# A change to a kernel

A Trainium2 kernel in raw Bass. Each change is traced through the code before it is run; then its result is given, and at the end why.

## The inputs

From the reference program:

~~~python
kernel_name = 'mk_adj_resnorm_d2_adj_r2_a6fed8'
_drawn_inputs = setup_inputs
def setup_inputs(seed: int=0):
    np.random.seed(seed)
    _w = jnp.asarray
    def _rec_inputs():
        import jax
        import jax.numpy as jnp
        _gk = jax.random.key(seed)
        x = -0.0005207 + 1.001 * jax.random.normal(jax.random.fold_in(_gk, 1), (4096, 128), jnp.float32)
        _a = jax.random.bernoulli(jax.random.fold_in(_gk, 2), 0.000976562, (4096, 4096))
        _a = jnp.logical_or(_a, jnp.swapaxes(_a, -1, -2))
        _a = jnp.logical_or(_a, jnp.eye(4096, dtype=bool))
        adj = _a.astype(jnp.int32)
        return (x, adj)
    x, adj = _rec_inputs()
    def _L0_gnn_setup():
        import jax, jax.numpy as jnp
        import numpy as np
        N = 4096
        D_IN = 128
        D_HID = 128
        D_OUT = 128
        key = jax.random.key(seed)
        k_x, k_a, k_q, k_k, k_v = jax.random.split(key, 5)
        X = jax.random.normal(k_x, (N, D_IN), dtype=jnp.float32)
        A = jax.random.randint(k_a, (N, N), 0, 2, dtype=jnp.int32)
        A = A * (1 - jnp.eye(N, dtype=jnp.int32))
        Wq = jax.random.normal(k_q, (D_IN, D_HID), dtype=jnp.float32) / 10.0
        Wk = jax.random.normal(k_k, (D_IN, D_HID), dtype=jnp.float32) / 10.0
        Wv = jax.random.normal(k_v, (D_IN, D_OUT), dtype=jnp.float32) / 10.0
        return {'X': X, 'A': A, 'Wq': Wq, 'Wk': Wk, 'Wv': Wv}
    _L0_gnn_all = _L0_gnn_setup()
    _L0_gnn_in = {k: v for k, v in _L0_gnn_all.items() if k in ('Wq', 'Wk', 'Wv')}
    del _L0_gnn_all
    def _L1_gnn_setup():
        import jax, jax.numpy as jnp
        import numpy as np
        N = 4096
        D_IN = 128
        D_OUT = 128
        NEG_INF = -9000000000000000.0
        key = jax.random.key(seed)
        k1, k2, k3, k4 = jax.random.split(key, 4)
        node_features = jax.random.normal(k1, (N, D_IN), dtype=jnp.float32)
        adjacency_matrix = jax.random.randint(k2, (N, N), 0, 2, dtype=jnp.int32)
        W = jax.random.normal(k3, (D_OUT, D_IN), dtype=jnp.float32) / np.sqrt(D_IN)
        b_W = jnp.zeros((D_OUT,), dtype=jnp.float32)
        a_vec = jax.random.normal(k4, (2 * D_OUT,), dtype=jnp.float32) / np.sqrt(2 * D_OUT)
        b_a = jnp.zeros((1,), dtype=jnp.float32)
        return {'node_features': node_features, 'adjacency_matrix': adjacency_matrix, 'W': W, 'b_W': b_W, 'a_vec': a_vec, 'b_a': b_a}
    _L1_gnn_all = _L1_gnn_setup()
    _L1_gnn_in = {k: v for k, v in _L1_gnn_all.items() if k in ('W', 'b_W', 'a_vec', 'b_a')}
    del _L1_gnn_all
    return {'x': x, 'adj': adj, 'L0_gnn_Wq': _L0_gnn_in['Wq'], 'L0_gnn_Wk': _L0_gnn_in['Wk'], 'L0_gnn_Wv': _L0_gnn_in['Wv'], 'L1_gnn_W': _L1_gnn_in['W'], 'L1_gnn_b_W': _L1_gnn_in['b_W'], 'L1_gnn_a_vec': _L1_gnn_in['a_vec'], 'L1_gnn_b_a': _L1_gnn_in['b_a']}
def setup_inputs(seed=0):
    import zlib
    import numpy as np
    out = dict(_drawn_inputs(seed))
    spreads = {'L1_gnn_b_W': (0.0, 0.1)}
    factors = {}
    for name, (base, spread) in spreads.items():
        noise = np.random.default_rng([zlib.crc32(name.encode()), seed]).standard_normal(out[name].shape)
        drawn = base * np.exp(spread * noise) if base else spread * noise
        out[name] = jnp.asarray(drawn.astype(out[name].dtype))
    for name, factor in factors.items():
        out[name] = (out[name] * factor).astype(out[name].dtype)
    return out
~~~

## The kernel

This version passes the check below. Parts that the changes do not touch are left out, as marked.

~~~python
from contextlib import ExitStack
import numpy as np
import concourse.bass as bass
from concourse import mybir
F32 = mybir.dt.float32
# ... lines 6 to 11 stand in the diff
P = 128
EPS = 1e-5
SLOPE = 0.2
MAX_EXP = 13.5
# ... lines 16 to 21 left out
def graph_layers(nc, x, adj, Wq, Wk, Wv, W, b, a_vec, b_a, out, force_general=False):
    N, D = x.shape
    assert D == P and N == 4096
    T = N // P
    Q = 4
    QUADS = T // Q
    G = 4
# ... lines 29 to 34 stand in the diff
    PW = 512
    CHUNKS = N // CW
    PARTS = 4
    LOADS = PARTS * CHUNKS * G
    SLOTS = 8
    NA = 3
    NE = 8
# ... lines 42 to 48 stand in the diff
    NEXT_HALF = 3
    U_READY, CENTRE_READY, BB_READY, M0_READY, CS_READY = 3, 5, 7, 8, 9
    DEN_READY, ROWS_READY, W2_READY = 10, 12, 13
    DIAG_AT = 40
# ... lines 53 to 62 left out
    with ExitStack() as ctx:
# ... lines 64 to 67 left out
        banks = ctx.enter_context(nc.psum_tensor("banks", [P, 8, 512], F32))
        bank = [banks[:, i, :] for i in range(8)]
        def wide(i):
            return banks[:, i:i + 2, :].rearrange("p b c -> p (b c)")
        def quad(i):
            return banks[:, i:i + 2, :].rearrange("p b (h c) -> p (b h) c", h=2)
        ps_acc = [[bank[0], bank[1]], [bank[2], bank[3]]]
        ps_y0 = [quad(0), quad(2)] + [quad(2)] * (QUADS - 2)
        ps_xt = [bank[7], bank[4], bank[6]] + [bank[7]] * (QUADS - 3)
        ps_at = [bank[4 + i][:, :].bitcast(F16) for i in range(NA)]
# ... lines 78 to 84 stand in the diff
        ps_w2 = bank[7]
        ident = sb("ident", [P, P])
        ident16 = sb("ident16", [P, P], F16)
# ... lines 88 to 101 left out
        a16 = a8[:, :, :, :].rearrange("p k r n -> p (k r n)").bitcast(F16).rearrange(
            "p (k r i w e) -> p k r i w e", k=2, r=TG, i=2, e=2)
        e_sb = sb("e_sb", [P, NE, GW])
        e_half = e_sb[:, :, :].rearrange("p k n -> p (k n)").bitcast(F16).rearrange(
            "p (k n h) -> p k n h", k=NE, h=2)
        x_sb = sb("x_sb", [P, T, D])
        xhat_st = sb("xhat_st", [P, T, D + 2])
        xhat, st_cols = xhat_st[:, :, 0:D], xhat_st[:, :, D:D + 2]
        feat = sb("feat", [P, 2, Q, D])
# ... lines 111 to 116 stand in the diff
        out_sb = sb("out_sb", [P, TG, D])
        junk = sb("junk", [P, 2, Q, D])
        last_row = sb("last_row", [P, P])
        less_last = sb("less_last", [P, P])
# ... lines 121 to 138 left out
        v_exp = sb("v_exp", [P, T])
        cr_exp = sb("cr_exp", [P, 2, T])
        cr_word = sb("cr_word", [P, 2, T])
        cr_half = cr_word[:, :, :].rearrange("p k t -> p (k t)").bitcast(F16).rearrange(
# ... lines 143 to 145 left out
        frv = sb("frv", [P, T])
        frstd = sb("frstd", [P, 2, Q])
        diag = sb("diag", [P, T], I32)
        ext = sb("ext", [P, 4])
        checks = sb("checks", [P, T + 4])
# ... lines 151 to 157 left out
        x_loaded = [sem(f"x_loaded{i}") for i in range(QUADS)]
# ... lines 159 to 182 left out
        r_ready = sem("r_ready")
# ... lines 184 to 189 left out
        mm_done = sem("mm_done")
        acc_copied = sem("acc_copied")
        half_done = sem("half_done")
        fin_mm = sem("fin_mm")
        rden_ready = sem("rden_ready")
        y_ready = sem("y_ready")
# ... lines 196 to 210 left out
        def group_at(slot, offset):
            g, rest = divmod(slot - offset, U)
            return g - 1 if rest == 0 and 1 <= g < G else None
        def quad_tiles(i):
            return slice(Q * i, Q * (i + 1))
# ... lines 216 to 220 left out
        s_col = sb("s_col", [P, T])
# ... lines 222 to 246 left out
        KEPT = [4 * QUADS, 7 * QUADS]
# ... lines 248 to 253 left out
        def tensor_general(pe):
# ... lines 255 to 259 left out
            def turned(src):
                for i in range(QUADS):
                    for q in range(Q):
                        ins = nc.tensor.transpose(bank[0][:, q * P:(q + 1) * P], src[:, Q * i + q, :],
                                                  ident[:, :])
                    product(ins)
            def by_rows(w):
                for i in range(QUADS):
                    product(nc.tensor.matmul(bank[0][:, :], w[:, :], xhat_t[:, i * QW:(i + 1) * QW],
                                             start=True, stop=True))
            def by_cols(w, bias_row):
                for i in range(QUADS):
                    for q in range(Q):
                        t = Q * i + q
                        dst = bank[0][:, q * P:(q + 1) * P]
                        ins = nc.tensor.matmul(dst, xhat_t[:, t * P:(t + 1) * P], w[:, :], start=True,
# ... lines 276 to 279 left out
            def tiles(n):
                with pe.Fori(0, T) as t:
# ... lines 282 to 293 left out
                    pe.wait_ge(g_pt_kept[n], QUADS * (t + 1))
                    for j in range(T):
                        ins = nc.tensor.matmul(bank[0][:, 0:D], p_t[:, j * P:(j + 1) * P], values[:, j, :],
                                               start=(j == 0), stop=(j == T - 1))
# ... lines 298 to 310 left out
            for t in range(T):
                ins = nc.tensor.matmul(bank[1][:, t:t + 1], xhat_t[:, t * P:(t + 1) * P], u[:, 0:1],
# ... lines 313 to 315 left out
        def scalar_general(act):
            with if_general(act):
                kept = [0]
                def keep(dst):
                    kept[0] += 1
                    act.wait_ge(g_made, kept[0])
                    nc.scalar.copy(dst, bank[0][:, :]).then_inc(g_kept, 1)
                def keep_all(dst):
                    for i in range(QUADS):
                        keep(dst(i))
                def cols(buf):
# ... lines 327 to 329 left out
                def tiles(n):
                    with act.Fori(0, T) as t:
# ... lines 332 to 335 left out
                        for c in range(QUADS):
                            act.wait_ge(g_pt[n], QUADS * t + c + 1)
                            nc.scalar.copy(p_t[:, c * QW:(c + 1) * QW], bank[c][:, :]).then_inc(g_pt_kept[n], 1)
# ... lines 339 to 342 left out
                keep_all(cols(xhat_t))
                keep_all(cols(q_t))
                keep_all(cols(k_t))
# ... lines 346 to 348 left out
                keep_all(cols(xhat_t))
                keep_all(cols(k_t))
                keep_all(by_tile(values))
                tiles(1)
        def sync_general(sp):
            with if_general(sp):
                for q in range(2):
                    sp.wait_ge(stored[q], 16 * G)
# ... lines 357 to 361 left out
            for q in range(2):
                sp.wait_ge(stored[q], 16 * G)
        def gpsimd_general(pool):
            with if_general(pool):
                for n in range(2):
                    with pool.Fori(0, T) as t:
# ... lines 368 to 370 left out
        def vector_general(dve):
            with if_general(dve):
                def tiles(n):
                    dve.wait_ge(g_kept, KEPT[n])
                    with dve.Fori(0, T) as t:
# ... lines 376 to 380 left out
                        if n == 0:
# ... lines 382 to 386 left out
                            step(nc.vector.tensor_tensor(own, own, ident[:, :], ALU.add))
                            step(nc.vector.tensor_scalar(mask, mask, -1.0, -1.0, ALU.add, ALU.max))
                            step(nc.vector.tensor_scalar(mask, mask, 1.0, FLT_MAX, ALU.min, ALU.mult))
                            for c in range(QUADS):
                                dve.wait_ge(g_prod[n], QUADS * t + c + 1)
                                cc = slice(c * QW, (c + 1) * QW)
                                step(nc.vector.tensor_tensor(scores_row[:, cc], bank[c][:, :], mask[:, cc],
                                                             ALU.add))
                        else:
                            step(nc.vector.tensor_copy(s_cur[:, :], s_col[:, bass.ds(t, 1)]))
                            step(nc.vector.tensor_scalar(scores_row, k_t, s_cur[:, :], None, ALU.add))
# ... lines 398 to 402 left out
                            step(nc.vector.tensor_scalar(mask, mask, -1.0, NEG, ALU.add, ALU.mult))
                            step(nc.vector.tensor_tensor(scores_row, scores_row, mask, ALU.add))
                        step(nc.vector.reduce_max(neg_max[:, :], scores_row, AX))
                        step(nc.vector.tensor_scalar(neg_max[:, :], neg_max[:, :], -1.0, None, ALU.mult))
                        step(nc.vector.tensor_scalar(scores_row, scores_row, neg_max[:, :], -FLT_MAX, ALU.add,
# ... lines 408 to 411 left out
                        step(nc.vector.tensor_scalar(yg, bank[0][:, 0:D], rden[:, 0, 0:1], None, ALU.mult))
                        x_in = x_sb if n == 0 else xhat
                        step(nc.vector.tensor_tensor(y[:, 0:1, :], y[:, 0:1, :], x_in[:, bass.ds(t, 1), :],
                                                     ALU.add))
# ... lines 416 to 420 left out
                        step(nc.vector.tensor_scalar(frv[:, 0:1], ss[:, 0, 0:1], 1.0 / D, EPS, ALU.mult, ALU.add))
                        assert done[0] == VARIED[n]
                        dve.wait_ge(g_rstd[n], t + 1)
                        dst = xhat[:, bass.ds(t, 1), :] if n == 0 else out_sb[:, 0:1, :]
                        step(nc.vector.tensor_scalar(dst, y[:, 0:1, :], frstd[:, 0, 0:1], None, ALU.mult))
# ... lines 426 to 430 left out
                nc.vector.tensor_scalar(s_col[:, :], bank[1][:, 0:T], cs[:, 0:1], None,
                                        ALU.add).then_inc(g_small, 1)
                dve.wait_ge(g_small, 2)
                tiles(1)
        with nc.Block() as block:
            @block.sync
            def _(sp):
                def load_x(i):
                    sp.dma_start(x_sb[:, quad_tiles(i), :], x_t[:, i, :, :]).then_inc(x_loaded[i], 16)
                def load(m):
                    n, part = divmod(m, PARTS)
                    g, c = divmod(n, CHUNKS)
                    k, h = divmod(part, 2)
                    col = c * CW + k * PW
                    if m >= SLOTS:
                        sp.wait_ge(codes_ready, m - SLOTS + 1)
                    sp.dma_start(a_parts[:, m % SLOTS, :, :],
                                 adj_t[:, 2 * g + h, :, col:col + PW]).then_inc(a_loaded[m % SLOTS], 16)
                def store(g, q):
                    if 2 * g + q < 2 * G - 1:
                        sp.wait_ge(out_ready, 2 * g + q + 1)
                    else:
                        sp.wait_ge(out_scaled, 2)
# ... lines 454 to 461 stand in the diff
                load(2)
                load(3)
                for i in range(4, QUADS):
                    load_x(i)
                for m in range(4, SLOTS):
                    load(m)
                for m in range(SLOTS, LOADS):
                    load(m)
# ... lines 470 to 474 left out
                for g in range(G - 2, G):
# ... lines 476 to 479 left out
            def _(pool):
# ... lines 481 to 499 left out
                def biases():
                    pool.wait_ge(norm_ready, 1)
                    nc.gpsimd.tensor_scalar(bias[:, 2:3], norm_u[:, :], D ** 0.5, cs[:, 0:1],
                                            ALU.mult, ALU.add).then_inc(bias_ready, 1)
                    nc.gpsimd.tensor_scalar(bias[:, 0:1], norm_u[:, :], (1 - SLOPE) * D ** 0.5, None,
                                            ALU.mult).then_inc(bias_ready, 1)
                    nc.gpsimd.tensor_scalar(bias[:, 1:2], norm_u[:, :], -0.5 * D ** 0.5, float(np.log(V_SCALE)),
                                            ALU.mult, ALU.add).then_inc(bias_ready, 1)
# ... lines 508 to 510 left out
                def root(i):
                    if i >= 2:
# ... lines 513 to 515 left out
                        nc.gpsimd.tensor_scalar(rv[:, i % 2, :], mean_var[:, i % 2, :, 1], EPS, None,
                                                ALU.add).then_inc(rv_ready, 1)
                    pool.wait_ge(rv_ready, i + 1)
                    nc.gpsimd.tensor_tensor(rstd[:, i % 2, :], rv[:, i % 2, :],
                                            minus_half[:, :].broadcast_to([P, Q]), ALU.pow).then_inc(rstd_ready, 1)
                def divide(i):
                    pool.wait_ge(rstd_ready, i + 1)
                    nc.gpsimd.tensor_tensor(xhat_st[:, quad_tiles(i), :], xhat_st[:, quad_tiles(i), :],
                                            rstd[:, i % 2, :].unsqueeze(2).broadcast_to([P, Q, D + 2]),
                                            ALU.mult).then_inc(xhat_later, 1)
                def words(i):
                    ts = quad_tiles(i)
                    pool.wait_ge(exps_ready, 3 * i + 3)
                    nc.gpsimd.tensor_scalar(cr_half[:, :, ts, 1], cr_exp[:, :, ts], BELOW, None,
                                            ALU.mult).then_inc(words_ready, 1)
                    pool.wait_ge(words_ready, 2 * i + 1)
                    nc.gpsimd.tensor_tensor(cr_half[:, :, ts, 0], cr_exp[:, :, ts], cr_half[:, :, ts, 1],
                                            ALU.subtract).then_inc(words_ready, 1)
                def features(i, half=None):
                    ts, rs = quad_tiles(i), slice(0, Q)
                    made, kept = feat_ready, parts_ready
                    if half is not None:
                        ts, rs = slice(Q // 2 * half, Q // 2 * (half + 1)), slice(Q // 2 * half, Q // 2 * (half + 1))
                    if half == 0:
                        made, kept = feat_half, parts_half
                    f = feat[:, i % 2, rs, :]
                    n = rs.stop - rs.start
                    pool.wait_ge(exps_ready, 3 * i + 1)
                    wait_xhat(pool, i)
                    if i >= 2:
                        pool.wait_ge(parts_ready, 2 * (i - 1))
                    nc.gpsimd.tensor_tensor(f[:, :, 0:D - 1], xhat[:, ts, 0:D - 1],
                                            v_exp[:, ts].unsqueeze(2).broadcast_to([P, n, D - 1]),
                                            ALU.mult).then_inc(made, 1)
                    nc.gpsimd.tensor_copy(f[:, :, D - 1], v_exp[:, ts]).then_inc(made, 1)
                    pool.wait_ge(made, 2 * i + 2)
                    nc.gpsimd.tensor_copy(fh[:, ts, :], f).then_inc(kept, 1)
                    pool.wait_ge(kept, 2 * i + 1)
                    nc.gpsimd.tensor_tensor(fl[:, ts, :], f, fh[:, ts, :], ALU.subtract).then_inc(kept, 1)
                def finish(g, q):
                    n = 2 * g + q
                    if n < 2 * G - 1:
# ... lines 558 to 562 left out
                    nc.gpsimd.tensor_tensor(frstd[:, q, :], frv[:, Q * n:Q * (n + 1)],
                                            minus_half[:, :].broadcast_to([P, Q]), ALU.pow).then_inc(frstd_ready, 1)
                    if n == 2 * G - 1:
                        return
                    pool.wait_ge(frstd_ready, n + 1)
                    if g >= 1:
                        pool.wait_ge(stored[q], 16 * g)
                    nc.gpsimd.tensor_tensor(out_sb[:, quad_tiles(q), :], y[:, quad_tiles(q), :],
                                            frstd[:, q, :].unsqueeze(2).broadcast_to([P, Q, D]),
# ... lines 572 to 579 stand in the diff
                    root(i)
                    divide(i)
                words(2)
                root(4)
                divide(4)
                features(2)
                words(3)
                root(5)
                divide(5)
                words(4)
                features(3)
                for i in (6, 7):
                    root(i)
                    divide(i)
                    words(i - 1)
                    features(i - 2)
                words(7)
                features(6)
                features(7)
                for g in range(G):
# ... lines 600 to 603 left out
            def _(act):
# ... lines 605 to 609 left out
                def copy_xt(i):
                    act.wait_ge(xt_ready, i + 1)
                    if i >= 4:
                        act.wait_ge(y0_ready, i - 3)
                    nc.scalar.copy(x_tr[:, i % 4, :], ps_xt[i][:, :]).then_inc(xt_copied, 1)
                def keep(i):
                    act.wait_ge(y0_ready, i + 1)
                    nc.scalar.copy(xhat_st[:, quad_tiles(i), :], ps_y0[i][:, :, 0:D + 2]).then_inc(y0_kept, 1)
# ... lines 618 to 630 left out
                                         scale=1 - SLOPE).then_inc(exps_ready, 1)
                    nc.scalar.activation(exp_c, st_cols[:, ts, 1], ACT.Exp, bias=bias[:, 0:1],
                                         scale=SLOPE - 1).then_inc(exps_ready, 1)
                def rows(g, h, src):
# ... lines 635 to 641 stand in the diff
                    act.wait_ge(a_loaded[m % SLOTS], 16 * (m // SLOTS + 1))
                    if n >= 2:
                        act.wait_ge(at_ready, 4 * (n - 2) + 2 * (k + 1))
                    nc.scalar.activation(a8[:, n % 2, Q * h:Q * (h + 1), k * PW:(k + 1) * PW],
# ... lines 646 to 648 left out
                def copy_acc(g, h):
                    act.wait_ge(mm_done, 2 * U * (g + 1))
                    if g >= 1:
                        act.wait_ge(fin_mm, 2 * g)
                    nc.scalar.copy(acc_t[:, h * HW:(h + 1) * HW], ps_acc[g % 2][h][:, :]).then_inc(acc_copied, 1)
                def squares(g, q):
                    act.wait_ge(y_ready, 2 * g + q + 1)
                    if g >= 1:
                        act.wait_ge(frv_ready, 2 * g + q - 1)
                    for r in range(Q):
                        ins = nc.scalar.activation(junk[:, q, r, :], y[:, Q * q + r, :], ACT.Square,
# ... lines 660 to 668 stand in the diff
                copy_xt(2)
                codes(1)
                rows(0, 1, ps_row2)
                copy_xt(3)
# ... lines 673 to 675 left out
                for slot in range(S):
                    if 4 <= slot + 4 < QUADS:
                        copy_xt(slot + 4)
                    if 3 <= slot + 3 < QUADS:
# ... lines 680 to 684 left out
                    for h in range(2):
                        if slot % U == R_AT[h] and slot // U + 1 < G:
                            rows(slot // U + 1, h, ps_row)
# ... lines 688 to 690 left out
                    for q in range(2):
                        if (g := group_at(slot, SQUARE_AT + NEXT_HALF * q)) is not None:
                            squares(g, q)
                g = G - 1
# ... lines 695 to 705 stand in the diff
                    nc.scalar.activation(junk[:, 1, r, :], y[:, Q + r, :], ACT.Square,
                                         accum_out=ss[:, 1, r:r + 1]).then_inc(ss_ready, 1)
                act.wait_ge(frstd_ready, 2 * G)
# ... lines 709 to 715 left out
            def _(dve):
# ... lines 717 to 722 left out
                step(nc.vector.tensor_copy(ident16[:, :], ident[:, :]))
                step(nc.vector.tensor_tensor(less_last[:, :], ident[:, :], last_row[:, :], ALU.add))
# ... lines 725 to 728 left out
                nc.vector.tensor_tensor(m0_t[:, :], ps_m0[:, 0:D], ident[:, :], ALU.add).then_inc(vec_const, 1)
# ... lines 730 to 734 left out
                nc.vector.scalar_tensor_tensor(out=bb[:, 0:1], in0=acol[:, 0:1], scalar=acol[:, 1:2], in1=bcol[:, :],
                                               op0=ALU.add, op1=ALU.mult).then_inc(vec_const, 1)
# ... lines 737 to 756 left out
                def stats(i):
# ... lines 758 to 766 left out
                    nc.vector.scalar_tensor_tensor(out=moments[:, 0, :], in0=bn[:, :, 2], scalar=D * EPS,
                                                   in1=bn[:, :, 5], op0=ALU.add, op1=ALU.add).then_inc(moments_ready, 1)
# ... lines 769 to 771 left out
                    nc.vector.scalar_tensor_tensor(out=rv[:, i % 2, :], in0=moments[:, 0, :], scalar=1.0 / D,
                                                   in1=moments[:, 1, :], op0=ALU.mult,
                                                   op1=ALU.add).then_inc(rv_ready, 1)
# ... lines 775 to 790 left out
                def divide(i, cols):
                    ins = nc.vector.tensor_tensor(xhat_st[:, quad_tiles(i), cols], ps_y0[i][:, :, cols],
                                                  rstd[:, i % 2, :].unsqueeze(2).broadcast_to(
                                                      [P, Q, cols.stop - cols.start]), ALU.mult)
                    if cols.start == D:
# ... lines 796 to 798 left out
                def words(i):
                    ts = quad_tiles(i)
                    dve.wait_ge(exps_ready, 3 * i + 3)
                    nc.vector.tensor_scalar(cr_half[:, :, ts, 1], ps_exp[i], BELOW, None,
                                            ALU.mult).then_inc(words_ready, 1)
                    dve.wait_ge(words_ready, 2 * i + 1)
                    nc.vector.tensor_tensor(cr_half[:, :, ts, 0], ps_exp[i], cr_half[:, :, ts, 1],
                                            ALU.subtract).then_inc(words_ready, 1)
                def edges(s, b):
                    g, t = divmod(s, U)
                    k = 2 * s + b
                    if b == 0:
                        dve.wait_ge(at_ready, s + 1)
                        if t == 0:
                            dve.wait_ge(r_ready, 2 * (g + 1))
                        if g == 0 and t % 2 == 0:
                            dve.wait_ge(words_ready, t + 2)
                    if k >= NE:
                        dve.wait_ge(mm_done, k - NE + 1)
                    nc.vector.scalar_tensor_tensor(out=e_sb[:, k % NE, :], in0=R[:, g % 2, :],
                                                   scalar=cr_word[:, 0, 2 * t + b:2 * t + b + 1],
                                                   in1=ps_code[s % NA][:, :, b], op0=ALU.max,
                                                   op1=ALU.mult).then_inc(p_ready, 1)
                def half_edges(s, b, h):
# ... lines 823 to 825 left out
                    dve.wait_ge(r_ready, h + 1)
                    cols = slice(h * HW, (h + 1) * HW)
                    nc.vector.scalar_tensor_tensor(out=e_sb[:, k, cols], in0=R[:, 0, cols], scalar=cr_word[:, 0, k:k + 1],
                                                   in1=ps_code[s][:, cols, b], op0=ALU.max,
                                                   op1=ALU.mult).then_inc(p_half if h == 0 else p_ready, 1)
                def divisors(g, q, ps):
                    dve.wait_ge(fin_mm, 2 * g + q + 1)
                    nc.vector.reciprocal(rden[:, q, :], ps[:, :, D]).then_inc(rden_ready, 1)
                def residuals(g, q, ps, rs):
# ... lines 835 to 839 left out
                    for r in rs:
                        ins = nc.vector.scalar_tensor_tensor(out=y[:, Q * q + r, :], in0=ps[:, r, 0:D],
                                                             scalar=rden[:, q, r:r + 1],
                                                             in1=xhat[:, Q * n + r, :], op0=ALU.mult, op1=ALU.add)
                    if rs[-1] == Q - 1:
                        ins.then_inc(y_ready, 1)
                def variances(g, q):
                    n = 2 * g + q
                    dve.wait_ge(ss_ready, n + 1)
                    nc.vector.tensor_scalar(frv[:, Q * n:Q * (n + 1)], ss[:, q, :], 1.0 / D, EPS, ALU.mult,
                                            ALU.add).then_inc(frv_ready, 1)
                scores, inner = slice(D, D + 2), slice(0, D)
                stats(0)
                stats(1)
# ... lines 854 to 862 stand in the diff
                divide(1, inner)
                half_edges(1, 0, 0)
                half_edges(1, 1, 0)
# ... lines 866 to 870 left out
                for slot in range(2, S):
                    for b in range(2):
                        if slot + 1 < QUADS:
# ... lines 874 to 876 left out
                        for q in range(2):
                            at = FIN_AT + NEXT_HALF * q
                            if b == 0 and (g := group_at(slot, at)) is not None:
                                divisors(g, q, quad(2 * (g % 2)))
                            if b == 1 and (g := group_at(slot, at)) is not None:
                                residuals(g, q, quad(2 * (g % 2)), (0, 1))
                            if b == 0 and (g := group_at(slot, at + 1)) is not None:
                                residuals(g, q, quad(2 * (g % 2)), (2, 3))
# ... lines 885 to 887 left out
                g = G - 1
                variances_left = [(h, q) for h in range(G - 1) for q in range(2)
                                  if U * (h + 1) + VARY_AT + NEXT_HALF * q >= S]
# ... lines 891 to 900 left out
                nc.vector.tensor_tensor(ext[:, 1:2], ext[:, 1:2], bias[:, 2:3], ALU.add).then_inc(verdict, 1)
                nc.vector.scalar_tensor_tensor(out=ext[:, 2:3], in0=norm_u[:, :], scalar=-0.5 * D ** 0.5,
                                               in1=ext[:, 2:3], op0=ALU.mult, op1=ALU.add).then_inc(verdict, 1)
                nc.vector.tensor_scalar(checks[:, T + 3:T + 4], ext[:, 3:4], 1.0, None, ALU.is_ge).then_inc(verdict, 1)
                dve.wait_ge(verdict, 8)
                for c, most in ((0, MAX_EXP), (1, MAX_EXP), (2, MAX_F)):
                    nc.vector.tensor_scalar(checks[:, T + c:T + c + 1], ext[:, c:c + 1], most, None,
                                            ALU.is_le).then_inc(verdict, 1)
                divisors(g, 0, quad(0))
                residuals(g, 0, quad(0), (0, 1, 2, 3))
                variances(g, 0)
                ps = quad(4)
                for k in range(2):
                    dve.wait_ge(fin_mm, 2 * g + 2 + k)
# ... lines 915 to 920 stand in the diff
                                                       op1=ALU.add).then_inc(y_last, 1)
                for r in (2, 3):
                    dve.wait_ge(y_last, r + 1)
                    ins = nc.vector.bn_stats(bn[:, r, :], y[:, Q + r, :])
                ins.then_inc(bn_ready, 1)
                dve.wait_ge(ss_ready, 2 * G + 1)
                nc.vector.tensor_scalar(frv[:, T - Q:T - 2], ss[:, 1, 0:2], 1.0 / D, EPS, ALU.mult,
                                        ALU.add).then_inc(frv_last, 1)
                dve.wait_ge(bn_ready, QUADS + 1)
                nc.vector.scalar_tensor_tensor(out=moments[:, 0, 2:4], in0=bn[:, 2:4, 2], scalar=D * EPS,
                                               in1=bn[:, 2:4, 5], op0=ALU.add, op1=ALU.add).then_inc(moments_ready, 1)
# ... lines 932 to 934 left out
                nc.vector.scalar_tensor_tensor(out=frv[:, T - 2:T], in0=moments[:, 0, 2:4], scalar=1.0 / D,
                                               in1=moments[:, 1, 2:4], op0=ALU.mult, op1=ALU.add).then_inc(frv_last, 1)
                dve.wait_ge(frv_last, 2)
                nc.vector.tensor_scalar(checks[:, 0:T], frv[:, :], FLT_MAX, None, ALU.is_le).then_inc(verdict, 1)
                dve.wait_ge(verdict, 12)
                nc.vector.reduce_sum(held[:, :], checks[:, :], AX).then_inc(verdict, 1)
                dve.wait_ge(frstd_ready, 2 * G)
                dve.wait_ge(stored[1], 16 * g)
                nc.vector.tensor_tensor(out_sb[:, Q + 2:2 * Q, :], y[:, Q + 2:2 * Q, :],
                                        frstd[:, 1, 2:4].unsqueeze(2).broadcast_to([P, 2, D]),
                                        ALU.mult).then_inc(out_scaled, 1)
                dve.wait_ge(verdict_pe, 1)
                total = float((T + 4) * P)
                if force_general:
                    total += 1.0
                nc.vector.tensor_scalar(flag[:, :], ps_row[0:1, 0:1], total, None, ALU.not_equal).then_inc(verdict, 1)
                vector_general(dve)
            @block.tensor
            def _(pe):
                pe.wait_ge(consts_ready, 11)
                def x_turned(i):
                    pe.wait_ge(x_loaded[i], 16)
                    if i == 3:
                        pe.wait_ge(r_ready, 1)
# ... lines 959 to 963 left out
                def layer0(i):
                    pe.wait_ge(xt_copied, i + 1)
                    if i == 0:
                        pe.wait_ge(vec_const, M0_READY)
                    elif i == 1:
                        pe.wait_ge(vec_const, CS_READY)
                    elif i == 2:
                        pe.wait_ge(xhat_ready, 2)
                    elif i > 2:
                        pe.wait_ge(y0_kept, i - 2)
                    for q in range(Q):
                        ins = nc.tensor.matmul(ps_y0[i][:, q, 0:D + 2], x_tr[:, i % 4, q * P:(q + 1) * P],
                                               m0c_um[:, :], start=True, stop=True)
                    ins.then_inc(y0_ready, 1)
                def spread(g, h, dst):
# ... lines 979 to 981 left out
                    elif g > 0:
                        pe.wait_ge(r_ready, 2 * g + h)
                    elif h > 0:
# ... lines 985 to 990 stand in the diff
                def weights(n):
                    if n == 0:
                        pe.wait_ge(avec_loaded, 16)
                        pe.wait_ge(w_loaded, 16)
                        nc.tensor.matmul(ps_u[:, 0:2], w_nat[:, :], acol[:, :], start=True,
                                         stop=True).then_inc(pe_const, 1)
                        pe.wait_ge(wv_loaded, 16)
                        nc.tensor.transpose(ps_m0[:, 0:D], wv[:, :], ident[:, :]).then_inc(pe_const, 1)
                        pe.wait_ge(vec_const, U_READY)
                        nc.tensor.matmul(ps_u[:, 2:4], centre, u[:, :], start=True, stop=True).then_inc(pe_const, 1)
                    else:
                        pe.wait_ge(vec_const, CENTRE_READY)
                        nc.tensor.matmul(ps_m0[:, 0:D + 2], m0_t[:, :], centre_u[:, :], start=True,
                                         stop=True).then_inc(pe_const, 1)
                        pe.wait_ge(vec_const, BB_READY)
                        pe.wait_ge(biases_loaded, 16 * 2)
                        nc.tensor.matmul(ps_cs[:, 0:2], ones[:, :], bb[:, :], start=True, stop=False,
                                         skip_group_check=True)
                        nc.tensor.matmul(ps_cs[:, 0:1], ones[0:1, :], ba[:, :], start=False, stop=True,
                                         skip_group_check=True).then_inc(pe_const, 1)
                def weights2(n):
                    if n == 0:
                        pe.wait_ge(xt_copied, QUADS)
# ... lines 1014 to 1021 left out
                def turn(s):
                    n, c = divmod(s, 4)
                    if c % 2 == 0:
                        pe.wait_ge(codes_ready, PARTS * n + c + 2)
                    if s == 2:
                        pe.wait_ge(r_ready, 2)
                    if s >= NA:
                        pe.wait_ge(p_ready, 2 * (s - NA + 1))
                    for r in range(TG):
                        ins = nc.tensor.transpose(ps_at[s % NA][:, r * P:(r + 1) * P],
                                                  a16[:, n % 2, r, c // 2, :, c % 2], ident16[:, :])
                    ins.then_inc(at_ready, 1)
                def half_turn(s, h):
                    pe.wait_ge(codes_ready, h + 1)
                    for r in range(Q * h, Q * (h + 1)):
                        ins = nc.tensor.transpose(ps_at[s][:, r * P:(r + 1) * P], a16[:, 0, r, 0, :, s], ident16[:, :])
                    ins.then_inc(at_half if h == 0 else at_ready, 1)
                def half_sums(s, h):
                    if h == 0:
                        if s == 0:
                            pe.wait_ge(xhat_ready, 1)
                            pe.wait_ge(parts_half, 2)
                        else:
# ... lines 1045 to 1051 stand in the diff
                    g, t = divmod(s, U)
                    if t == 0:
                        if g == 1:
                            pe.wait_ge(y0_kept, QUADS - 2)
                        else:
                            pe.wait_ge(y_ready, 2 * (g - 1))
                    if g == 0 and t % 2 == 0:
# ... lines 1059 to 1073 stand in the diff
                    if q == 0:
                        pe.wait_ge(acc_copied, 2 * g + 2)
# ... lines 1076 to 1081 stand in the diff
                        ins = nc.tensor.matmul(ps[:, r, 0:D + 1], acc_t[:, c:c + P], w2c_den[:, :], start=True,
                                               stop=True)
                    return ins
                def last_sums():
                    units = range(S - HALVED, S)
# ... lines 1087 to 1105 stand in the diff
                pe.wait_ge(vec_const, 1)
# ... lines 1107 to 1116 stand in the diff
                x_turned(2)
                keep_busy(ps_row, 8)
                spread(0, 0, ps_row)
                pe.wait_ge(xhat_ready, 1)
                keep_busy(bank[1], 10)
# ... lines 1122 to 1127 left out
                layer0(2)
                half_sums(0, 1)
                layer0(3)
# ... lines 1131 to 1133 left out
                layer0(4)
                x_turned(5)
                turn(3)
                for slot in range(2, S):
                    if slot in W2_AT:
                        weights2(W2_AT.index(slot))
                    for h in range(2):
                        if slot % U == SPREAD_AT[h] and slot // U + 1 < G:
                            spread(slot // U + 1, h, ps_row)
# ... lines 1143 to 1149 stand in the diff
                    if slot + 3 < QUADS:
# ... lines 1151 to 1159 stand in the diff
                pe.br("pe_tail")
                nc.switch_bb("pe_general", parent=before)
                tensor_general(pe)
# ... lines 1163 to 1165 left out
                nc.tensor.matmul(ps_row[0:1, 0:1], held[:, :], ones[:, 0:1], start=True,
# ... lines 1167 to 1186 left out
~~~

## The check

Each version is built for the chip and then run in the instruction-level simulator with its race detector on. The run must end, and the outputs must be finite and agree with the reference within bounds. A version can fail by a data race, a semaphore race, a deadlock, NaN or inf, wrong values, a read of memory that it has not written, or a refusal by the build. The simulator fills memory that was never written with NaN and refuses most reads of bytes that still belong to an earlier tile. The race detector takes semaphore waits and drains, with what follows from them, as order. Queue order serves between TensorE's matmuls and transposes, except in the row-tile case below; on another engine it does not order a compute instruction's write after an earlier compute instruction's read, whatever the distance. It also counts as data races, when nothing orders them, two engines on one PSUM bank and 32-partition quadrant, reads included; two matmuls from different row tiles of one tiling mode into one bank and quadrant; and two Pool instructions in which different Q7 cores both read or both write the same 16 partitions, the cores being counted from each operand's start partition. A wait on an engine's compute instruction covers its earlier compute instructions. Most reads of SBUF or PSUM bytes last written under another tensor's name are refused, padding included.

## Change 1, to the kernel above

~~~diff
--- before.py
+++ after.py
@@ -6,6 +6,7 @@
 F16 = mybir.dt.float16
 F8 = mybir.dt.float8e4
 I32 = mybir.dt.int32
+I16 = mybir.dt.int16
 ALU = mybir.AluOpType
 ACT = mybir.ActivationFunctionType
 AX = mybir.AxisListType.X
@@ -29,6 +30,7 @@
     TG = T // G
     GW = TG * P
     HW = GW // 2
+    LAST = GW - 2 * P
     U = 16
     S = G * U
     CW = 1024
@@ -42,7 +44,7 @@
     CODES_AHEAD = 4
     EXPS_AT = (1, 2, 3, 4, 6, 8)
     HALVED = 3
-    FIRST = QUADS - 4
+    LATE = QUADS + 1
     W2_AT, W2_KEPT_AT = (5, 8), (8, 11)
     SPREAD_AT, R_AT = (11, 13), (12, 14)
     ACC_AT, PROJECT_AT, FIN_AT, SQUARE_AT, VARY_AT = 4, 5, 8, 10, 12
@@ -78,7 +80,9 @@
         ps_code = [bank[4 + i][:, :].bitcast(F8).rearrange("p (n b) -> p n b", b=2) for i in range(NA)]
         ps_row = bank[7]
         ps_row2 = bank[6]
+        ps_parts = ps_row[:, :].bitcast(F16).rearrange("p (h n) -> p h n", h=2)
         ps_exp = [bank[4 + i][:, 256:256 + 2 * Q].rearrange("p (k q) -> p k q", k=2) for i in range(2)]
+        ps_last = ps_row[:, 0:2 * P]
         ps_u = bank[5]
         ps_m0 = bank[6]
         ps_cs = bank[3]
@@ -111,6 +115,7 @@
         f_parts = sb("f_parts", [P, 2, T, D], F16)
         fh, fl = f_parts[:, 0, :, :], f_parts[:, 1, :, :]
         R = sb("R", [P, 2, GW])
+        R_parts = R[:, :, :].rearrange("p g n -> p (g n)").bitcast(I16).rearrange("p (g n h) -> p g h n", g=2, h=2)
         x_tr = sb("x_tr", [P, 4, Q * P])
         acc_t = sb("acc_t", [P, GW])
         y = sb("y", [P, TG, D])
@@ -454,8 +459,8 @@
                     sp.dma_start(out_t[:, 2 * g + q, :, :], out_sb[:, quad_tiles(q), :]).then_inc(stored[q], 16)
                 load_x(0)
                 sp.dma_start(acol[:, :], a_cols, allow_slow_non_contiguous=True).then_inc(avec_loaded, 16)
+                load(0)
                 load_x(1)
-                load(0)
                 load_x(2)
                 load(1)
                 load_x(3)
@@ -572,8 +577,8 @@
                                             ALU.mult).then_inc(out_ready, 1)
                 biases()
                 root(0)
+                features(0, 0)
                 root(1)
-                features(0, 0)
                 features(0, 1)
                 features(1)
                 for i in (2, 3):
@@ -635,7 +640,11 @@
                     act.wait_ge(row_ready, 2 * g + h + 1)
                     if g >= 2:
                         act.wait_ge(p_ready, 2 * U * (g - 1))
-                    nc.scalar.copy(R[:, g % 2, h * HW:(h + 1) * HW], src[:, :]).then_inc(r_ready, 1)
+                    if g == 0:
+                        nc.scalar.copy(R[:, 0, h * HW:(h + 1) * HW], src[:, :]).then_inc(r_ready, 1)
+                    else:
+                        nc.scalar.copy(R_parts[:, g % 2, :, h * HW:(h + 1) * HW],
+                                       ps_parts.bitcast(I16)).then_inc(r_ready, 1)
                 def codes(m):
                     n, part = divmod(m, PARTS)
                     k, h = divmod(part, 2)
@@ -660,9 +669,9 @@
                                                    accum_out=ss[:, q, r:r + 1])
                     ins.then_inc(ss_ready, 1)
                 copy_xt(0)
-                copy_xt(1)
                 act.wait_ge(consts_ready, 12)
                 codes(0)
+                copy_xt(1)
                 exps(0)
                 exps(1)
                 rows(0, 0, ps_row)
@@ -695,11 +704,9 @@
                 act.wait_ge(fin_mm, 2 * g)
                 act.wait_ge(half_done, 1)
                 nc.scalar.copy(acc_t[:, 0:HW], ps_acc[g % 2][0][:, :]).then_inc(acc_copied, 1)
+                act.wait_ge(half_done, 2)
+                nc.scalar.copy(acc_t[:, HW:GW], ps_acc[g % 2][1][:, :]).then_inc(acc_copied, 1)
                 squares(g, 0)
-                act.wait_ge(half_done, 2)
-                for k in range(2):
-                    cols = slice(k * HW // 2, (k + 1) * HW // 2)
-                    nc.scalar.copy(acc_t[:, HW:GW][:, cols], ps_acc[g % 2][1][:, cols]).then_inc(acc_copied, 1)
                 act.wait_ge(frv_ready, 2 * g)
                 for r in range(2):
                     act.wait_ge(y_last, r + 1)
@@ -854,9 +861,9 @@
                 dve.wait_ge(rstd_ready, 1)
                 divide(0, scores)
                 divide(0, inner)
+                words(0)
                 dve.wait_ge(rstd_ready, 2)
                 divide(1, scores)
-                words(0)
                 words(1)
                 half_edges(0, 0, 0)
                 half_edges(0, 1, 0)
@@ -915,6 +922,11 @@
                     nc.vector.reciprocal(rden[:, 1, 2 * k:2 * k + 2], ps[:, 2 * k:2 * k + 2, D]).then_inc(rden_ready, 1)
                     dve.wait_ge(rden_ready, 2 * g + 2 + k)
                     dve.wait_ge(out_ready, 2 * g)
+                    if k == 0:
+                        dve.wait_ge(half_done, 3)
+                        dve.wait_ge(acc_copied, 2 * G)
+                        nc.vector.tensor_tensor(acc_t[:, LAST:GW], ps_last[:, :], acc_t[:, LAST:GW],
+                                                ALU.add).then_inc(acc_copied, 1)
                     for r in (2 * k, 2 * k + 1):
                         nc.vector.scalar_tensor_tensor(out=y[:, Q + r, :], in0=ps[:, r, 0:D], scalar=rden[:, 1, r:r + 1],
                                                        in1=xhat[:, T - Q + r, :], op0=ALU.mult,
@@ -985,6 +997,12 @@
                         pe.wait_ge(xt_copied, 3)
                     for q in range(Q):
                         t = TG * g + Q * h + q
+                        if g > 0:
+                            for part in range(2):
+                                ins = nc.tensor.transpose(ps_parts[:, part, q * P:(q + 1) * P],
+                                                          cr_half[:, 1, t:t + 1, part].broadcast_to([P, P]),
+                                                          ident16[:, :])
+                            continue
                         ins = nc.tensor.transpose(dst[:, q * P:(q + 1) * P],
                                                   cr_word[:, 1, t:t + 1].broadcast_to([P, P]), ident[:, :])
                     ins.then_inc(row_ready, 1)
@@ -1045,7 +1063,7 @@
                             pe.wait_ge(parts_ready, 2)
                     for b in range(2):
                         pe.wait_ge(p_half if h == 0 else p_ready, 2 * s + b + 1)
-                        ins = products(s, b, h)
+                        ins = products(s, b, halves[h])
                         if h == 1:
                             ins.then_inc(mm_done, 1)
                 def sums(s):
@@ -1059,15 +1077,18 @@
                         pe.wait_ge(parts_ready, 2 * (t // 2 + 1))
                     for b in range(2):
                         pe.wait_ge(p_ready, 2 * s + b + 1)
-                        products(s, b, 0)
-                        products(s, b, 1).then_inc(mm_done, 1)
-                def products(s, b, h):
+                        products(s, b, halves[0])
+                        products(s, b, halves[1]).then_inc(mm_done, 1)
+                def products(s, b, cols):
                     g, t = divmod(s, U)
                     k, j = 2 * s + b, 2 * t + b
-                    cols = slice(h * HW, (h + 1) * HW)
+                    h, first = divmod(cols.start, HW)
+                    dst, opened = ps_acc[g % 2][h][:, first:first + cols.stop - cols.start], j == 0
+                    if cols.start == LAST:
+                        dst, opened = ps_last[:, :], k == 2 * (S - HALVED)
                     for n, (f, part) in enumerate(((fl, 1), (fh, 1), (fh, 0))):
-                        ins = nc.tensor.matmul(ps_acc[g % 2][h][:, :], f[:, j, :], e_half[:, k % NE, cols, part],
-                                               start=(j == 0 and n == 0), stop=(j == T - 1 and n == 2))
+                        ins = nc.tensor.matmul(dst, f[:, j, :], e_half[:, k % NE, cols, part],
+                                               start=(opened and n == 0), stop=(j == T - 1 and n == 2))
                     return ins
                 def project(g, q, ps):
                     pe.wait_ge(acc_copied, 2 * g + q + 1)
@@ -1076,6 +1097,7 @@
                     else:
                         pe.wait_ge(y_ready, 2 * g + 1)
                     projections(q, ps, range(Q)).then_inc(fin_mm, 1)
+                halves = slice(0, HW), slice(HW, GW)
                 def projections(q, ps, rs):
                     for r in rs:
                         c = (Q * q + r) * P
@@ -1087,19 +1109,24 @@
                     for s in units:
                         for b in range(2):
                             pe.wait_ge(p_ready, 2 * s + b + 1)
-                            ins = products(s, b, 0)
+                            ins = products(s, b, slice(0, HW))
                     ins.then_inc(half_done, 1)
-                    for s in units:
-                        for b in range(2):
-                            ins = products(s, b, 1)
-                        if s == S - HALVED:
-                            pe.wait_ge(acc_copied, 2 * G - 1)
-                            pe.wait_ge(y_ready, 2 * G - 2)
-                            projections(0, quad(0), range(Q)).then_inc(fin_mm, 1)
-                    ins.then_inc(half_done, 1)
+                    pe.wait_ge(r_ready, 2 * G)
                     for k in range(2):
-                        pe.wait_ge(acc_copied, 2 * G + k)
-                        projections(1, quad(4), range(2 * k, 2 * k + 2)).then_inc(fin_mm, 1)
+                        for s in units:
+                            if s == S - 1:
+                                if k == 0:
+                                    pe.wait_ge(acc_copied, 2 * G - 1)
+                                    pe.wait_ge(y_ready, 2 * G - 2)
+                                    projections(0, quad(0), range(Q)).then_inc(fin_mm, 1)
+                                else:
+                                    pe.wait_ge(acc_copied, 2 * G)
+                                    projections(1, quad(4), range(2)).then_inc(fin_mm, 1)
+                            for b in range(2):
+                                ins = products(s, b, (slice(HW, LAST), slice(LAST, GW))[k])
+                        ins.then_inc(half_done, 1)
+                    pe.wait_ge(acc_copied, 2 * G + 1)
+                    projections(1, quad(4), range(2, 4)).then_inc(fin_mm, 1)
                 def keep_busy(ps, n):
                     for _ in range(n):
                         nc.tensor.matmul(ps[:, 0:P], ident16[:, :], ident16[:, :], start=True, stop=True)
@@ -1107,10 +1134,9 @@
                 keep_busy(bank[0], 8)
                 x_turned(0)
                 weights(0)
+                weights(1)
+                layer0(0)
                 x_turned(1)
-                weights(1)
-                keep_busy(bank[0], 4)
-                layer0(0)
                 layer0(1)
                 half_turn(0, 0)
                 half_turn(1, 0)
@@ -1143,7 +1169,7 @@
                     for q in range(2):
                         if (g := group_at(slot, PROJECT_AT + NEXT_HALF * q)) is not None:
                             project(g, q, quad(2 * (g % 2)))
-                    if FIRST < slot < S - NA:
+                    if LATE < slot < S - NA:
                         turn(slot + NA)
                     if slot < S - HALVED:
                         sums(slot)
@@ -1151,9 +1177,9 @@
                         layer0(slot + 3)
                     if slot + 4 < QUADS:
                         x_turned(slot + 4)
-                    if slot <= FIRST:
+                    if slot <= LATE:
                         turn(slot + 2)
-                    if slot == FIRST:
+                    if slot == LATE:
                         turn(slot + 3)
                 last_sums()
                 before = nc.cur_bb
~~~

### Trace

1. Hunks in order.
- `I16` and `LAST = GW - 2*P`: T=32, G=4, TG=8, GW=1024, HW=512, LAST=768, U=16, S=64, QUADS=8.
- `FIRST` (4) becomes `LATE` (9).
- `ps_parts`: bank 7 as fp16 [P,2,512]. `ps_last`: bank 7 columns 0:256. `R_parts`: int16 view of `R`.
- SP: `load(0)` moves before `load_x(1)`.
- Pool: `features(0,0)` moves before `root(1)`.
- ACT `rows`: for g>0, an int16 copy from bank 7 into `R_parts`.
- ACT start: `codes(0)` before `copy_xt(1)`. ACT end: whole second-half copy of bank 3, then `squares(g,0)`.
- DVE: `words(0)` earlier; a new add into `acc_t[:, 768:1024]`, with an `acc_copied` increment.
- PE: `spread` by fp16 halves, `products` by column slice, new `last_sums`, new start order, new `turn` schedule.

2. `spread` and `rows`, g>0. A transpose reads `cr_half[:, 1, t:t+1, part].broadcast_to([P, P])` and writes 128 fp16 at `ps_parts[:, part, q*128...]`. Input, identity and output are fp16. Four q by two parts give 1024 fp16 = 2048 bytes, exactly bank 7. The Trainium skill's PSUM page says such a transpose writes slots in pairs; each run is 128 long, unit step and even-aligned, so every element lands at its own address. Nothing accumulates in the bank then. `row_ready` still rises once per call, because `ins` is the last transpose after the `continue`.

3. Do the halves land in the right places? `R_parts` splits `(g n h)` with h innermost, so h=0 is the low half-word. `words` writes `cr_half[..., 1]` as the large part and `[..., 0]` as the remainder, over the same words as `cr_word`; part p goes to half p. The copy is [P,2,512] to [P,2,512], int16 to int16, and every int16 is exact in fp32. ScalarE may read PSUM in any dtype, and the narrow write goes to SBUF. Both halves of each word are written before `r_ready`, which `edges` awaits as `2*(g+1)`. g=1 fills R[1], g=2 waits `p_ready` 32 before refilling R[0]. Closed.

4. PE start: `x_turned(0)`, `weights(0)`, `weights(1)`, `layer0(0)`, `x_turned(1)`, `layer0(1)`, `half_turn(0,0)`. Banks: 7, then 5 and 6, then 6 and 3, then 0 and 1, then 4, then 2 and 3, then 4. `layer0(1)` waits `CS_READY` before taking bank 3. ACT now runs `codes(0)` before `copy_xt(1)`, so can `half_turn(0,0)`, waiting only `codes_ready` 1, overwrite bank 4 while ACT still reads it? `layer0(1)` precedes it on PE and waits `xt_copied` 2, which is `copy_xt(1)`. Closed.

5. Can the new start stall? `codes(0)` needs `a_loaded[0]`, and SP issues `load(0)` without a wait. `copy_xt(1)` needs `x_turned(1)`, which follows `layer0(0)`; that needs `xt_copied` 1, from the copy before `codes(0)`. DVE `stats(1)` then gets `y0_ready` 2. `root(0)` gives `rstd_ready` 1; DVE divides quad 0; `exps(0)` follows; `words(0)` needs `exps_ready` 3. Pool `features(0,0)` needs `exps_ready` 1 and the quad 0 xhat, both ahead of DVE's wait for `rstd_ready` 2. `root(1)` follows it, so no printed edge closes a cycle. The inner waits of `exps` are left out.

6. Does the earlier `words(0)` meet PE in bank 4? After `half_turn(0,0)`, PE goes to banks 5, 6, 7 and 1. `words(0)` stays before `half_edges`, whose `p_half` the PE awaits in `half_sums(0,0)`. The exact place of the second `half_turn(0,1)` is left out, but the relative order of `words` and `half_edges` is unchanged. Closed as far as printed.

7. `turn` schedule. Slot 2 does `turn(4)`, slot 5 `turn(7)`, slot 9 `turn(11)` and `turn(12)`, slot 10 `turn(13)`, slot 60 `turn(63)`: each once. `turn(s)` waits `p_ready` 2*(s-2). At slot 9, `turn(11)` needs 18 and `turn(12)` needs 20; `sums(9)` has just awaited 20. Slot 10 needs 22 for `turn(13)`, before `sums(10)`: `edges(10)` needs `at_ready` 11 and has 13. Its slots in `e_sb` need `mm_done` up to 14, and 20 is there. No stall.

8. `products`. `halves` is assigned in the enclosing function before any call. `slice(0,512)` gives h=0; `slice(512,1024)` gives h=1; `slice(512,768)` gives bank 3 columns 0:256 with no start; `slice(768,1024)` goes to bank 7 with `opened` at k=122. The first k of the tail is 2*61=122, so the bank is cleared once and six products times three parts accumulate. Stop falls at j=31, k=127.

9. Is bank 7 free? `pe.wait_ge(r_ready, 2 * G)` awaits all eight `rows` reads. The last `spread` is at slot 45, the last `rows` at slot 46. The later verdict matmul depends on `held`, computed after DVE's read of `ps_last`. Closed.

10. Tail counts. `half_done` goes 1 (bank 2), 2 (bank 3 columns 0:256), 3 (bank 7). `acc_copied` is 6 after three groups, ACT makes 7 and 8, DVE waits 8 and makes 9. No earlier wait can be met by the DVE increment. PE waits 7 before rows 0 to 3, 8 before rows 4 and 5 (acc columns 512:768), 9 before rows 6 and 7 (768:1024). `fin_mm` becomes 7, 8, 9, matching the DVE waits 7, 8, 9.

11. Tail cycle? PE reaches `half_done` 2 needing `acc_copied` 7 and `y_ready` 6; ACT copies bank 3 whole and makes 8; PE writes rows 4 and 5, then `half_done` 3 without DVE. DVE then adds and makes 9. ACT's `squares(3,0)` is now after the second copy, which needs only PE. No cycle.

12. Tail banks and bytes. After `half_done` 2, PE writes banks 7, 4 and 5, so ACT's read of bank 3 is alone. DVE reads bank 7 after `half_done` 3, while PE waits or writes bank 5. DVE's add has one PSUM operand, writes 768:1024, and PE reads only 0:768 before 9. Sums: bank 3 columns 256:512 hold k up to 121, bank 7 holds 122 to 127. Banks 4 and 5 are free because the first loop awaited `p_ready` 128.

13. Does the group check object? A [P,512] group in bank 3 is continued on columns 0:256 only, and the matmul that carries its stop writes those columns; no matmul with a stop writes columns 256:512 before they are read. The passing code puts `skip_group_check=True` on `ps_cs`, where a [P,2] group is continued on one column; `products` has no such flag. The Trainium skill's PSUM page says `last_mm` has no effect on hardware and a synchronised mid-group read is allowed, so values are right. What the check tests is not printed, and this remains open.

14. All traced waits, banks and values close. The riskiest new access is the add of `ps_last` into `acc_t`, closed by `dve.wait_ge(half_done, 3)` and `dve.wait_ge(acc_copied, 2 * G)`. The remaining doubt is a refusal over the partly closed group in bank 3, which no printed line establishes. Forecast: it passes.

Verdict before the run: it passes the check (chance of passing: 68 in 100).

### Result

The version passed the check.

## Why change 1 passed

A near version failed with a data race:

~~~text
PsumBankConflict: PSUM bank conflict (core 0): Activation READ(banks) and the earlier PE WRITE(banks) both use PSUM bank 3, partitions 0-31, and nothing orders them: the earlier instruction is PE instruction #1467 and engine Activation is only synchronized with PE instructions through #1464.
Prior Instruction I-3731 :  PE Matmult out=[dt.float32@banks_set+1792:[[4096, 128], [1, 256]]] in=[dt.float16@e_sb_set+5632:[[16384, 128], [2, 256]], dt.float16@f_parts_set+3328:[[8192, 128], [1, 128]]] start_tensor_calc=False stop_tensor_calc=False tile_size=(128, 128) tile_position=(0, 0) 
[cut]
~~~

From that version to this one:

~~~diff
--- before.py
+++ after.py
@@ -31,5 +31,5 @@
     GW = TG * P
     HW = GW // 2
-    QW4 = HW // 2
+    LAST = GW - 2 * P
     U = 16
     S = G * U
@@ -83,4 +83,5 @@
         ps_parts = ps_row[:, :].bitcast(F16).rearrange("p (h n) -> p h n", h=2)
         ps_exp = [bank[4 + i][:, 256:256 + 2 * Q].rearrange("p (k q) -> p k q", k=2) for i in range(2)]
+        ps_last = ps_row[:, 0:2 * P]
         ps_u = bank[5]
         ps_m0 = bank[6]
@@ -704,10 +705,7 @@
                 act.wait_ge(half_done, 1)
                 nc.scalar.copy(acc_t[:, 0:HW], ps_acc[g % 2][0][:, :]).then_inc(acc_copied, 1)
-                for k in range(2):
-                    act.wait_ge(half_done, 2 + k)
-                    cols = slice(k * QW4, (k + 1) * QW4)
-                    nc.scalar.copy(acc_t[:, HW:GW][:, cols], ps_acc[g % 2][1][:, cols]).then_inc(acc_copied, 1)
-                    if k == 0:
-                        squares(g, 0)
+                act.wait_ge(half_done, 2)
+                nc.scalar.copy(acc_t[:, HW:GW], ps_acc[g % 2][1][:, :]).then_inc(acc_copied, 1)
+                squares(g, 0)
                 act.wait_ge(frv_ready, 2 * g)
                 for r in range(2):
@@ -925,4 +923,9 @@
                     dve.wait_ge(rden_ready, 2 * g + 2 + k)
                     dve.wait_ge(out_ready, 2 * g)
+                    if k == 0:
+                        dve.wait_ge(half_done, 3)
+                        dve.wait_ge(acc_copied, 2 * G)
+                        nc.vector.tensor_tensor(acc_t[:, LAST:GW], ps_last[:, :], acc_t[:, LAST:GW],
+                                                ALU.add).then_inc(acc_copied, 1)
                     for r in (2 * k, 2 * k + 1):
                         nc.vector.scalar_tensor_tensor(out=y[:, Q + r, :], in0=ps[:, r, 0:D], scalar=rden[:, 1, r:r + 1],
@@ -1081,9 +1084,10 @@
                     k, j = 2 * s + b, 2 * t + b
                     h, first = divmod(cols.start, HW)
-                    to = slice(first, first + cols.stop - cols.start)
+                    dst, opened = ps_acc[g % 2][h][:, first:first + cols.stop - cols.start], j == 0
+                    if cols.start == LAST:
+                        dst, opened = ps_last[:, :], k == 2 * (S - HALVED)
                     for n, (f, part) in enumerate(((fl, 1), (fh, 1), (fh, 0))):
-                        ins = nc.tensor.matmul(ps_acc[g % 2][h][:, to], f[:, j, :], e_half[:, k % NE, cols, part],
-                                               start=(j == 0 and n == 0), stop=(j == T - 1 and n == 2),
-                                               skip_group_check=cols.stop - cols.start < HW)
+                        ins = nc.tensor.matmul(dst, f[:, j, :], e_half[:, k % NE, cols, part],
+                                               start=(opened and n == 0), stop=(j == T - 1 and n == 2))
                     return ins
                 def project(g, q, ps):
@@ -1108,4 +1112,5 @@
                             ins = products(s, b, slice(0, HW))
                     ins.then_inc(half_done, 1)
+                    pe.wait_ge(r_ready, 2 * G)
                     for k in range(2):
                         for s in units:
@@ -1119,5 +1124,5 @@
                                     projections(1, quad(4), range(2)).then_inc(fin_mm, 1)
                             for b in range(2):
-                                ins = products(s, b, slice(HW + k * QW4, HW + (k + 1) * QW4))
+                                ins = products(s, b, (slice(HW, LAST), slice(LAST, GW))[k])
                         ins.then_inc(half_done, 1)
                     pe.wait_ge(acc_copied, 2 * G + 1)
~~~

The place most easily broken is the tail, where ScalarE empties bank 3 while TensorE still has products for columns 768:1024.

The near version put those in the other half of the same bank. Its message names a PE write at `banks_set+1792`: bank 3 starts at 3*512 = 1536, so this is column 256, width 256. The Activation read is likely the `k == 0` copy of columns 0:256 after `act.wait_ge(half_done, 2 + k)`. Disjoint columns do not help: the message gives bank 3, partitions 0-31, and Activation is ordered only through PE #1464, while the write is #1467. The rule, from the message and the Trainium skill's PSUM page, is bank times quadrant, reads included.

Here `dst, opened = ps_last[:, :], k == 2 * (S - HALVED)` sends those products to bank 7, so nothing writes bank 3 after `half_done` 2 while ACT copies it whole. `opened` clears bank 7 at k = 122, and DVE adds the two partial sums after `half_done` 3 and `acc_copied` 8. `pe.wait_ge(r_ready, 2 * G)` keeps the new use of bank 7 behind the eight `rows` copies.

The trace in hindsight. The decisive steps are 9 and 12: bank 7 is free, and bank 3 has no writer during ACT's copy. The counts recompute: k = 122 to 127, `acc_copied` 7, 8, 9, `fin_mm` 7, 8, 9, last `rows` at slot 46, `turn(12)` needing 20.

Step 12 is false in "while PE waits or writes bank 5": rows 6 and 7 follow `pe.wait_ge(acc_copied, 2 * G + 1)`, and 9 comes from that same add, so during its read PE only waits.

Step 13's doubt is settled: the run accepted the bank 3 group, whose stop is on columns 0:256 only, without `skip_group_check`. Steps 5 and 6 rested on left-out lines of `exps` and on the unseen place of `half_turn(0, 1)`; the run shows no race there in the simulator, and the chip is not run.

To carry over. When an accumulator is drained in column pieces so that copies overlap later matmuls, check that the engine's read and the remaining matmuls use different PSUM banks or quadrants, not just different columns. If the remainder moves to another bank, check its first start flag, its earlier readers and the order of the final add.
